# A change to a kernel

A Trainium2 kernel in Tile. Each change is traced through the code before it is run; then its result is given, and at the end why.

## The inputs

From the reference program:

~~~python
kernel_name = 'mk_gnn_preln_d1_gnn_r8_ce48a6'
_drawn_inputs = setup_inputs
def setup_inputs(seed: int=0):
    np.random.seed(seed)
    _w = jnp.asarray
    def _rec_inputs():
        import jax
        import jax.numpy as jnp
        _gk = jax.random.key(seed)
        x = -0.000202 + 1 * jax.random.normal(jax.random.fold_in(_gk, 1), (12500, 128), jnp.float32)
        src = jax.random.randint(jax.random.fold_in(_gk, 2), (400000,), 0, 12500, jnp.int32)
        dst = jax.random.randint(jax.random.fold_in(_gk, 3), (400000,), 0, 12500, jnp.int32)
        _o = jnp.argsort(dst, stable=True)
        src = src[_o]
        dst = dst[_o]
        edge_attr_32 = 0.000196303 + 1.00016 * jax.random.normal(jax.random.fold_in(_gk, 11), (400000, 32), jnp.float32)
        return (x, src, dst, edge_attr_32)
    x, src, dst, edge_attr_32 = _rec_inputs()
    def _L0_gnn_setup():
        import jax, jax.numpy as jnp
        import numpy as np
        N, E = (6250, 100000)
        ND, ED, OD = (128, 32, 128)
        key = jax.random.key(seed)
        ks = jax.random.split(key, 12)
        inp = {'x': jax.random.normal(ks[0], (N, ND), dtype=jnp.float32), 'ei': jax.random.randint(ks[1], (2, E), 0, N, dtype=jnp.int64), 'ea': jax.random.normal(ks[2], (E, ED), dtype=jnp.float32), 'w1': jax.random.normal(ks[3], (2 * ND + ED, OD), dtype=jnp.float32) / np.sqrt(2 * ND + ED), 'b1': jnp.zeros((OD,), dtype=jnp.float32), 'w2': jax.random.normal(ks[4], (OD, OD), dtype=jnp.float32) / np.sqrt(OD), 'b2': jnp.zeros((OD,), dtype=jnp.float32), 'w_ih': jax.random.normal(ks[5], (OD, 3 * ND), dtype=jnp.float32) / np.sqrt(OD), 'b_ih': jnp.zeros((3 * ND,), dtype=jnp.float32), 'w_hh': jax.random.normal(ks[6], (ND, 3 * ND), dtype=jnp.float32) / np.sqrt(ND), 'b_hh': jnp.zeros((3 * ND,), dtype=jnp.float32)}
        return inp
    _L0_gnn_all = _L0_gnn_setup()
    _L0_gnn_in = {k: v for k, v in _L0_gnn_all.items() if k in ('w1', 'b1', 'w2', 'b2', 'w_ih', 'b_ih', 'w_hh', 'b_hh')}
    del _L0_gnn_all
    return {'x': x, 'src': src, 'dst': dst, 'edge_attr_32': edge_attr_32, 'L0_gnn_w1': _L0_gnn_in['w1'], 'L0_gnn_b1': _L0_gnn_in['b1'], 'L0_gnn_w2': _L0_gnn_in['w2'], 'L0_gnn_b2': _L0_gnn_in['b2'], 'L0_gnn_w_ih': _L0_gnn_in['w_ih'], 'L0_gnn_b_ih': _L0_gnn_in['b_ih'], 'L0_gnn_w_hh': _L0_gnn_in['w_hh'], 'L0_gnn_b_hh': _L0_gnn_in['b_hh']}
def setup_inputs(seed=0):
    import zlib
    import numpy as np
    out = dict(_drawn_inputs(seed))
    spreads = {'L0_gnn_b1': (0.0, 0.1),
     'L0_gnn_b2': (0.0, 0.1),
     'L0_gnn_b_ih': (0.0, 0.766),
     'L0_gnn_b_hh': (0.0, 0.8)}
    factors = {}
    for name, (base, spread) in spreads.items():
        noise = np.random.default_rng([zlib.crc32(name.encode()), seed]).standard_normal(out[name].shape)
        drawn = base * np.exp(spread * noise) if base else spread * noise
        out[name] = jnp.asarray(drawn.astype(out[name].dtype))
    for name, factor in factors.items():
        out[name] = (out[name] * factor).astype(out[name].dtype)
    return out
~~~

## The kernel

This version passes the check below.

~~~python
from contextlib import ExitStack
import concourse.bass as bass
import concourse.tile as tile
from concourse import mybir
from concourse._compat import with_exitstack
from concourse.masks import make_identity
F32 = mybir.dt.float32
F16 = mybir.dt.float16
I32 = mybir.dt.int32
U8 = mybir.dt.uint8
BF16 = mybir.dt.bfloat16
ET = mybir.EngineType
AF = mybir.ActivationFunctionType
ALU = mybir.AluOpType
AX = mybir.AxisListType
N, E, D, DE = 12500, 400000, 128, 32
T = E // 128
SUP = 20
GRP = 4
GPS = SUP // GRP
SUP0 = T % SUP
NS = T // SUP + 1
W = 128 - DE
V = 36
LAST = N - W
NT = -(-N // 128)
NFULL = N // 128
BAT = (4,) + (8,) * 11 + (NFULL - 92, 1)
RAW = 20
GBUFS = 19
EARLY = 11
PLACE = 8
LOAD = 32
STEP = {"act": 4, "dve": 4, "sp": 2}
SPREAD = {"act": 30, "dve": 46, "sp": 12}
NR = 12672
H_AT = 16512
SCALE = 16.0
ROW = 512
FREE, HOLD = -1, -2
@with_exitstack
def tile_gnn(ctx: ExitStack, tc: tile.TileContext, x, src, srcT, dstT, eaT, w1, b1, w2T, b2,
             wih, bih, whh, bhh, out):
    nc = tc.nc
    ctx.enter_context(tc.manual_schedule())
    const = ctx.enter_context(tc.tile_pool(name="const", bufs=1))
    hT_all = const.tile([128, N], F32, name="hT_all")
    h_bytes = hT_all.bitcast(U8)
    gp = ctx.enter_context(tc.tile_pool(name="gp", bufs=GBUFS))
    p2 = ctx.enter_context(tc.tile_pool(name="p2", bufs=2))
    p4 = ctx.enter_context(tc.tile_pool(name="p4", bufs=8))
    p3i = ctx.enter_context(tc.tile_pool(name="p3i", bufs=3))
    early = ExitStack()
    ge = early.enter_context(tc.tile_pool(name="ge", bufs=EARLY, side="right"))
    ps2 = ctx.enter_context(tc.tile_pool(name="ps2", bufs=2, space=bass.MemoryType.PSUM))
    ps1 = ctx.enter_context(tc.tile_pool(name="ps1", bufs=1, space=bass.MemoryType.PSUM))
    dram = ctx.enter_context(tc.tile_pool(name="dram", bufs=1, space=bass.MemoryType.DRAM))
    groups = []
    def tiles(k):
        return (0 if k == 0 else SUP0 + (k - 1) * SUP, SUP0 + k * SUP)
    for k in range(NS):
        t, end = tiles(k)
        while t < end:
            n = min(GRP, end - t)
            groups.append((k, t, n))
            t += n
    NG = len(groups)
    first = {}
    last = {}
    for g, (k, t, n) in enumerate(groups):
        first.setdefault(k, g)
        last[k] = g
    JOBS0 = 2 * EARLY + GBUFS
    BEGIN = {"act": JOBS0, "dve": JOBS0, "sp": JOBS0}
    mode, order = {}, {}
    for m, n in SPREAD.items():
        order[m] = []
    for m, n in SPREAD.items():
        lo = BEGIN[m] + 30
        for i in range(n):
            g = lo + int((i + 0.5) * (NG - 4 - lo) / n)
            while g in mode:
                g += 1
            mode[g] = m
            order[m].append(g)
    CH = PLACE * SUP
    src_i = {}
    def indices(c):
        if c * CH < T:
            n = min(CH, T - c * CH)
            src_i[c] = p3i.tile([128, CH], I32, name="src_i")
            nc.sync.dma_start(src_i[c][:, :n], srcT[:, c * CH:c * CH + n])
    indices(0)
    NPL = -(-NS // PLACE)
    dst_i = {}
    def dst_tile(c):
        if c >= NPL:
            return
        t0, t1 = tiles(c * PLACE)[0], tiles(min(NS, (c + 1) * PLACE) - 1)[1]
        dst_i[c] = p3i.tile([128, PLACE * SUP], I32, name="dst_i", bufs=2)
        nc.sync.dma_start(dst_i[c][:, :t1 - t0], dstT[:, t0:t1])
    ident = const.tile([128, 128], F32, name="ident")
    make_identity(nc, ident)
    ident_bf = const.tile([128, 128], BF16, name="ident_bf")
    nc.vector.tensor_copy(ident_bf, ident)
    unscale = const.tile([128, 128], F16, name="unscale")
    nc.vector.tensor_scalar(unscale, ident, 1.0 / SCALE, None, op0=ALU.mult)
    iota = const.tile([128, V], F16, name="iota")
    nc.gpsimd.iota(iota, pattern=[[1, V]], base=0, channel_multiplier=0,
                   allow_small_or_imprecise_dtypes=True)
    A = dram.tile([N, 2 * D], F16, name="A")
    stats = [dram.tile([NT * 128, 1], F32, name=f"stats{i}") for i in range(2)]
    S = dram.tile([NR, D + 1], F32, name="S")
    G = {}
    def early_group(g):
        return g < EARLY or EARLY + GBUFS <= g < 2 * EARLY + GBUFS
    taker, rings = {}, {True: [], False: []}
    for g in range(NG):
        if g not in mode:
            ring = rings[early_group(g)]
            size = EARLY if early_group(g) else GBUFS
            taker[g] = ring[-size] if len(ring) >= size else -1
            ring.append(g)
    def gather(g):
        if g >= NG:
            return
        if g in mode:
            return
        k, t0, n = groups[g]
        pool = ge if early_group(g) else gp
        G[g] = pool.tile([128, GRP, D], F32, name="G")
        table = x if g < RAW else A
        rows = G[g] if g < RAW else G[g].bitcast(F16)
        for j in range(n):
            c, i = divmod(t0 + j, CH)
            nc.gpsimd.indirect_dma_start(
                out=rows[:, j, :], out_offset=None, in_=table,
                in_offset=bass.IndirectOffsetOnAxis(ap=src_i[c][:, i:i + 1], axis=0))
    for g in range(RAW):
        gather(g)
    def sub(k, j):
        shift = max(0, tiles(k)[0] * 128 * N // E - LAST)
        return min(max(j * GRP * 128 * N // E - 8 + shift, 0), W - V)
    offs = const.tile([128, 2, SUP], F32, name="offs")
    OHB = [[const.tile([128, GRP, W], F32, name=f"OH{j}_{i}") for i in range(2)]
           for j in range(GPS)]
    for j in range(GPS):
        for i, k in enumerate((1, NS - 1)):
            nc.vector.memset(offs[:, i, j * GRP:(j + 1) * GRP], float(sub(k, j)))
            nc.vector.memset(OHB[j][i], 0.0)
    w1a = const.tile([128, D], F32, name="w1a")
    nc.scalar.dma_start(w1a, w1[0:128, :])
    eps = const.tile([128, 1], F32, name="eps")
    nc.vector.memset(eps, 1e-5)
    ones = const.tile([1, 128], F32, name="ones")
    nc.vector.memset(ones, 1.0)
    brow = const.tile([33, 512], F32, name="brow")
    nc.vector.memset(brow, 0.0)
    TOT = [const.tile([128, 2 * W], F32, name=f"TOT{i}") for i in range(2)]
    DEG = [const.tile([33, 2 * W], F32, name=f"DEG{i}") for i in range(2)]
    for i in range(2):
        nc.vector.memset(TOT[i], 0.0)
        nc.vector.memset(DEG[i], 0.0)
        nc.vector.memset(DEG[i][32:33, :W], 1.0)
    def bn(pool, xs, P, n):
        b = pool.tile([128, SUP, 6], F32, name="bn")
        mv = pool.tile([128, SUP, 2], F32, name="mv")
        for j in range(n):
            nc.vector.bn_stats(b[:P, j, :], xs(j))
        for j in range(n):
            nc.vector.bn_aggr(mv[:P, j, :], b[:P, j, :])
        return mv
    def bn_sqrt(pool, mv, P, n):
        s = pool.tile([128, SUP], F32, name="s")
        nc.scalar.activation(s[:P, :n], mv[:P, :n, 1], AF.Sqrt, bias=eps[:P, :])
        return mv, s
    def bn_fin(pool, st, mvs, P, n):
        mv, s = mvs
        y = pool.tile([128, SUP], F32, name="y")
        nc.vector.reciprocal(y[:P, :n], s[:P, :n])
        v = pool.tile([128, SUP], F32, name="v")
        nc.vector.tensor_scalar(v[:P, :n], mv[:P, :n, 1], 1e-5, -0.5, op0=ALU.add, op1=ALU.mult)
        nc.vector.tensor_tensor(v[:P, :n], v[:P, :n], y[:P, :n], op=ALU.mult)
        nc.vector.tensor_tensor(v[:P, :n], v[:P, :n], y[:P, :n], op=ALU.mult)
        nc.vector.scalar_tensor_tensor(st[:P, :n, 0], v[:P, :n], 1.5, y[:P, :n],
                                       op0=ALU.add, op1=ALU.mult)
        nc.vector.scalar_tensor_tensor(st[:P, :n, 1], mv[:P, :n, 0], -1.0, st[:P, :n, 0],
                                       op0=ALU.mult, op1=ALU.mult)
    def relu_norm(o, xi, st):
        nc.scalar.activation(o, xi, AF.Relu, bias=st[:, 1:2], scale=st[:, 0:1])
    st_all = const.tile([128, NT, 2], F32, name="st_all")
    nc.vector.memset(st_all[:, NFULL, :], 0.0)
    with tc.tile_pool(name="pp", bufs=3) as pp:
        bats = [(sum(BAT[:b]), n) for b, n in enumerate(BAT)]
        xs = {}
        def PB(b):
            return 128 if bats[b][0] < NFULL else N - NFULL * 128
        def nodes(t, i0, n, P):
            return t[i0 * 128:i0 * 128 + n * P, :].rearrange("(i p) f -> p i f", p=P)
        def load(b):
            if b < len(bats):
                i0, n = bats[b]
                P = PB(b)
                xs[b] = pp.tile([128, 8, D], F32, name="xs", bufs=5)
                nc.sync.dma_start(xs[b][:P, :n, :], nodes(x, i0, n, P))
        mvs, asb = {}, {}
        def stat(b):
            if b < len(bats):
                i0, n = bats[b]
                mvs[b] = bn(pp, lambda j: xs[b][:PB(b), j, :], PB(b), n)
        def sqr(b):
            if b < len(bats):
                mvs[b] = bn_sqrt(pp, mvs[b], PB(b), bats[b][1])
        def fin(b):
            if b < len(bats):
                i0, n = bats[b]
                bn_fin(pp, st_all[:, i0:i0 + n, :], mvs.pop(b), PB(b), n)
        for b in range(5):
            load(b)
        w1b = const.tile([128, D], F32, name="w1b")
        nc.sync.dma_start(w1b, w1[128:256, :])
        wih_s = const.tile([128, 3 * D], F32, name="wih_s")
        nc.sync.dma_start(wih_s, wih)
        whh_s = const.tile([128, 3 * D], F32, name="whh_s")
        nc.sync.dma_start(whh_s, whh)
        w2T_s = const.tile([128, D], F32, name="w2T_s")
        nc.sync.dma_start(w2T_s, w2T)
        b2_s = const.tile([128, 1], F32, name="b2_s")
        nc.sync.dma_start(b2_s, b2.rearrange("(f o) -> f o", o=1))
        rows = const.tile([1, 6 * D + D], F32, name="rows")
        nc.sync.dma_start(rows[:, 0:384], bih.rearrange("(o f) -> o f", o=1))
        nc.sync.dma_start(rows[:, 384:768], bhh.rearrange("(o f) -> o f", o=1))
        nc.sync.dma_start(rows[:, 768:896], b1.rearrange("(o f) -> o f", o=1))
        RW = []
        for i in range(3):
            r = const.tile([128, D], F32, name=f"RW{i}")
            nc.sync.dma_start(r[W:128, :], w1[256:288, :])
            RW.append(r)
        indices(1)
        base_d = const.tile([1, NS - 1], I32, name="base_d")
        nc.sync.dma_start(base_d, dstT[0:1, SUP0::SUP])
        dst_tile(0)
        stat(0)
        sqr(0)
        fin(0)
        stat(1)
        sqr(1)
        chunks = [(b, c) for b, (i0, n) in enumerate(bats) for c in range(0, n, 4)]
        def chunk(q):
            b, c = chunks[q]
            i0, n = bats[b]
            return b, i0, c, min(n, c + 4), PB(b), (i0 + c) * 128
        pts, pas = {}, {}
        NC = len(chunks)
        for q in range(NC + 3):
            if q < NC:
                b, i0, c, e, P, n0 = chunk(q)
                if c == 0:
                    stat(b + 2)
                    fin(b + 1)
            if 1 <= q <= NC:
                b, i0, c, e, P, n0 = chunk(q - 1)
                pts[q - 1] = ps2.tile([128, 512], F32, name="oh")
                for j in range(c, e):
                    nc.tensor.transpose(pts[q - 1][:, (j - c) * P:(j - c + 1) * P],
                                        xs[b][:P, j, :], ident[:P, :P])
                if e == bats[b][1]:
                    load(b + 5)
            if q >= 3:
                b, i0, c, e, P, n0 = chunk(q - 3)
                if c == 0:
                    asb[b] = pp.tile([128, 8, 2 * D], F16, name="asb", bufs=2)
                hi, lo = asb[b][:P, c:e, :D], asb[b][:P, c:e, D:]
                pa = pas.pop(q - 3)[:P, :e - c, :]
                nc.scalar.activation(hi, pa, AF.Copy, scale=SCALE)
            if q < NC:
                b, i0, c, e, P, n0 = chunk(q)
                for j in range(c, e):
                    relu_norm(xs[b][:P, j, :], xs[b][:P, j, :], st_all[:P, i0 + j, :])
                if e == bats[b][1]:
                    sqr(b + 2)
            if 1 <= q <= NC:
                b, i0, c, e, P, n0 = chunk(q - 1)
                copy = nc.scalar.copy if q % 4 == 0 else nc.vector.tensor_copy
                copy(hT_all[:, n0:n0 + (e - c) * P], pts.pop(q - 1)[:, :(e - c) * P])
            if q >= 3:
                b, i0, c, e, P, n0 = chunk(q - 3)
                nc.vector.scalar_tensor_tensor(lo, pa, SCALE, hi, op0=ALU.mult,
                                               op1=ALU.subtract)
                if e == bats[b][1]:
                    nc.sync.dma_start(nodes(A, i0, e, P), asb[b][:P, :e, :])
            if 2 <= q <= NC + 1:
                b, i0, c, e, P, n0 = chunk(q - 2)
                pas[q - 2] = ps2.tile([128, GRP, D], F32, name="pre")
                for j in range(c, e):
                    nc.tensor.matmul(pas[q - 2][:P, j - c, :],
                                     hT_all[:, n0 + (j - c) * P:n0 + (j - c + 1) * P], w1a,
                                     start=True, stop=True)
        pt = ps2.tile([128, 512], F32, name="oh")
        stT = pp.tile([NT, 2, 128], F32, name="stT", bufs=1)
        for i in range(2):
            nc.tensor.transpose(pt[:NT, i * 128:(i + 1) * 128], st_all[:, :, i], ident)
        nc.vector.tensor_copy(stT.rearrange("i c p -> i (c p)"), pt[:NT, :256])
        for i in range(2):
            nc.sync.dma_start(stats[i].rearrange("(i p) o -> i (p o)", p=128), stT[:, i, :])
    p3 = ctx.enter_context(tc.tile_pool(name="p3", bufs=3, reuse_waits="tile"))
    base_f = const.tile([1, NS], F32, name="base_f")
    nc.vector.tensor_copy(base_f[:, 1:], base_d)
    nc.vector.memset(base_f[:, 0:1], 0.0)
    nc.vector.tensor_scalar(base_f, base_f, float(LAST), 0.0, op0=ALU.min, op1=ALU.max)
    base_i = const.tile([1, NS], I32, name="base_i")
    nc.vector.tensor_copy(base_i, base_f)
    base_b = const.tile([128, NS], F32, name="base_b")
    pm = ps1.tile([128, 512], F32, name="misc")
    nc.tensor.matmul(pm[:, :NS], ones, base_f, start=True, stop=True)
    nc.vector.tensor_copy(base_b, pm[:, :NS])
    dloc = const.tile([128, T], F16, name="dloc")
    lim = const.tile([128, 2, NPL], F32, name="lim")
    def place(c):
        if c >= NPL:
            return
        k0, k1 = c * PLACE, min(NS, (c + 1) * PLACE)
        t0, t1 = tiles(k0)[0], tiles(k1 - 1)[1]
        df = p2.tile([128, PLACE * SUP], F32, name="dst_f")
        nc.vector.tensor_copy(df[:, :t1 - t0], dst_i.pop(c)[:, :t1 - t0])
        if k0 == 0:
            nc.vector.tensor_copy(dloc[:, :SUP0], df[:, :SUP0])
        kb = max(k0, 1)
        tb = tiles(kb)[0]
        nc.vector.tensor_tensor(
            dloc[:, tb:t1].rearrange("p (k t) -> p k t", t=SUP),
            df[:, tb - t0:t1 - t0].rearrange("p (k t) -> p k t", t=SUP),
            base_b[:, kb:k1, None].to_broadcast([128, k1 - kb, SUP]), op=ALU.subtract)
        if k0 == 0:
            nc.vector.tensor_tensor(dloc[:, :SUP0], dloc[:, :SUP0], offs[:, 0, :SUP0],
                                    op=ALU.subtract)
        ke = min(k1, NS - 1)
        te = tb + (ke - kb) * SUP
        v = dloc[:, tb:te].rearrange("p (k t) -> p k t", t=SUP)
        nc.vector.tensor_tensor(v, v, offs[:, 0:1, :].to_broadcast([128, ke - kb, SUP]),
                                op=ALU.subtract)
        if ke < k1:
            nc.vector.tensor_tensor(dloc[:, te:t1], dloc[:, te:t1], offs[:, 1, :],
                                    op=ALU.subtract)
        nc.vector.tensor_reduce(lim[:, 0, c:c + 1], dloc[:, t0:t1], AX.X, ALU.max)
        nc.vector.tensor_reduce(lim[:, 1, c:c + 1], dloc[:, t0:t1], AX.X, ALU.min)
    place(0)
    dst_tile(1)
    b1b = const.tile([128, D], F32, name="b1b")
    pm = ps1.tile([128, 512], F32, name="nd")
    nc.tensor.matmul(pm[:, :D], ones, rows[:, 768:896], start=True, stop=True)
    nc.vector.tensor_copy(b1b, pm[:, :D])
    w2ih = const.tile([128, 3 * D], F32, name="w2ih")
    delta_r = const.tile([1, NS - 1], F32, name="delta_r")
    delta_c = const.tile([1, NS - 1], F32, name="delta_c")
    delta_i = const.tile([1, NS - 1], I32, name="delta_i")
    def node_setup():
        nc.vector.tensor_tensor(delta_r, base_f[:, 1:], base_f[:, :-1], op=ALU.subtract)
        nc.vector.tensor_scalar(delta_c, delta_r, float(W), 0.0, op0=ALU.min, op1=ALU.max)
        nc.vector.tensor_copy(delta_i, delta_c)
        pm = ps1.tile([128, 512], F32, name="nd")
        nc.tensor.matmul(pm[:, :384], w2T_s, wih_s, start=True, stop=True)
        nc.vector.tensor_copy(w2ih, pm[:, :384])
        pm = ps1.tile([128, 512], F32, name="misc")
        nc.tensor.matmul(pm[0:1, :384], b2_s, wih_s, start=True, stop=True)
        nc.vector.tensor_copy(brow[0:1, :384], pm[0:1, :384])
        nc.vector.tensor_tensor(rows[:, 0:256], rows[:, 0:256], rows[:, 384:640], op=ALU.add)
        nc.vector.tensor_copy(brow[32:33, 0:384], rows[:, 0:384])
        nc.vector.tensor_copy(brow[32:33, 384:512], rows[:, 640:768])
    flag = const.tile([1, 1], I32, name="flag")
    def check_windows():
        m = const.tile([128, 2], F32, name="lim1")
        nc.vector.tensor_reduce(m[:, 0:1], lim[:, 0, :], AX.X, ALU.max)
        nc.vector.tensor_reduce(m[:, 1:2], lim[:, 1, :], AX.X, ALU.min)
        bad = const.tile([128, 2], F32, name="bad")
        nc.vector.tensor_scalar(bad[:, 0:1], m[:, 0:1], float(V - 1), None, op0=ALU.is_gt)
        nc.vector.tensor_scalar(bad[:, 1:2], m[:, 1:2], 0.0, None, op0=ALU.is_lt)
        one = const.tile([128, 1], F32, name="one")
        nc.vector.tensor_tensor(one, bad[:, 0:1], bad[:, 1:2], op=ALU.max)
        pm = ps1.tile([128, 512], F32, name="misc")
        nc.tensor.transpose(pm[0:1, :128], one, ident)
        f = const.tile([1, 4], F32, name="flags")
        nc.vector.tensor_reduce(f[:, 0:1], pm[0:1, :128], AX.X, ALU.max)
        nc.vector.tensor_tensor(delta_r, delta_r, delta_c, op=ALU.not_equal)
        nc.vector.tensor_reduce(f[:, 1:2], delta_r, AX.X, ALU.max)
        nc.vector.tensor_scalar(f[:, 2:3], base_f[:, NS - 1:NS], float(LAST), None,
                                op0=ALU.not_equal)
        nc.vector.tensor_reduce(f[:, 3:4], f[:, 0:3], AX.X, ALU.max)
        nc.vector.tensor_copy(flag, f[:, 3:4])
    Ls, xw, hT, regs, dcol, OH, RT, HE, SEG = ({} for _ in range(9))
    def fetch(k):
        if k >= NS:
            return
        t0, t1 = tiles(k)
        Ls[k] = p3.tile([128, SUP * 128], F32, name="L", bufs=2)
        nc.sync.dma_start(Ls[k][W:128, :(t1 - t0) * 128], eaT[:, t0 * 128:t1 * 128])
    def fetch_window(k):
        if k >= NS:
            return
        b = nc.sync.value_load(base_i[0:1, k:k + 1], min_val=0, max_val=LAST)
        regs[k] = b
        xw[k] = p4.tile([W, D], F32, name="xw")
        nc.sync.dma_start(xw[k], x[bass.ds(b, W), :])
        dcol[k] = p4.tile([W, GPS], F32, name="dcol")
    def window(k):
        if k >= NS:
            return
        b = nc.scalar.value_load(base_i[0:1, k:k + 1], min_val=0, max_val=LAST)
        hT[k] = p4.tile([128, W], F32, name="hT")
        nc.scalar.copy(hT[k], hT_all[:, bass.ds(b, W)])
        yield
        pm = ps1.tile([128, 512], F32, name="misc")
        nc.tensor.matmul(pm[:W, :D], hT[k], w1b, start=True, stop=True)
        yield
        nc.vector.tensor_tensor(RW[k % 3][:W, :], pm[:W, :D], b1b[:W, :], op=ALU.add)
    def onehot(g):
        if g >= NG:
            return
        k, t0, n = groups[g]
        j = g - first[k]
        o = sub(k, j)
        if o != sub(1, j):
            nc.vector.memset(OHB[j][k % 2], 0.0)
        OH[g] = OHB[j][k % 2]
        nc.vector.tensor_tensor(
            OH[g][:, :n, o:o + V], dloc[:, t0:t0 + n, None].to_broadcast([128, n, V]),
            iota[:, None, :].to_broadcast([128, n, V]), op=ALU.is_equal)
    def raw_h(g):
        if g < RAW:
            for j in range(groups[g][2]):
                relu_norm(G[g][:, j, :], G[g][:, j, :], HE[g][:, j, :])
    def raw_stats(g):
        if g < RAW:
            n = groups[g][2]
            HE[g] = bn_sqrt(p2, bn(p2, lambda j: G[g][:, j, :], 128, n), 128, n)
    def raw_fin(g):
        if g < RAW:
            n = groups[g][2]
            st = p2.tile([128, GRP, 2], F32, name="st_raw", bufs=4)
            bn_fin(p2, st[:, :n, :], HE[g], 128, n)
            HE[g] = st
    PT, PP = {}, {}
    def flip(g):
        if g >= NG:
            return
        k, t0, n = groups[g]
        PT[g] = ps2.tile([128, 512], F32, name="oh")
        for j in range(n):
            nc.tensor.transpose(PT[g].bitcast(BF16)[:W, j * 128:(j + 1) * 128],
                                OH[g].bitcast(BF16)[:, j, 1::2], ident_bf)
    def unflip(g):
        if g >= NG:
            return
        k, t0, n = groups[g]
        c0 = (t0 - tiles(k)[0]) * 128
        nc.scalar.activation(Ls[k][:W, c0:c0 + n * 128], PT.pop(g).bitcast(BF16)[:W, :n * 128], AF.Copy,
                             accum_out=dcol[k][:, g - first[k]:g - first[k] + 1])
        if g < RAW:
            pt = ps1.tile([128, 512], F32, name="misc")
            for j in range(n):
                nc.tensor.transpose(pt[:, j * 128:(j + 1) * 128], G[g][:, j, :], ident)
            hT = p3.tile([128, 512], F32, name="hTe", bufs=2)
            nc.vector.tensor_copy(hT[:, :n * 128], pt[:, :n * 128])
            HE[g] = hT
    def pre(g):
        if g >= NG:
            return
        k, t0, n = groups[g]
        c0 = (t0 - tiles(k)[0]) * 128
        PP[g] = ps2.tile([128, GRP, D], F32, name="pre")
        rows = g not in HE
        if rows:
            parts = G.pop(g).bitcast(F16)
            for i in range(2):
                nc.tensor.matmul(PP[g][:, :n, :], unscale, parts[:, :n, i * D:(i + 1) * D],
                                 start=i == 0, stop=False)
        for j in range(n):
            nc.tensor.matmul(PP[g][:, j, :], Ls[k][:, c0 + j * 128:c0 + (j + 1) * 128],
                             RW[k % 3], start=not rows, stop=rows and j == n - 1)
            if not rows:
                nc.tensor.matmul(PP[g][:, j, :], HE[g][:, j * 128:(j + 1) * 128], w1a,
                                 start=False, stop=True)
    def relu(g):
        if g >= NG:
            return
        n = groups[g][2]
        RT[g] = p3.tile([128, GRP, D], F32, name="R", bufs=3)
        nc.scalar.activation(RT[g][:, :n, :], PP.pop(g)[:, :n, :], AF.Relu)
        G.pop(g, None)
        HE.pop(g, None)
    def seg(g):
        k, t0, n = groups[g]
        if g == first[k]:
            SEG[k] = ps2.tile([128, 512], F32, name="seg")
        for j in range(n):
            o = 0 if g == first[k] and j == 0 else sub(k, g - first[k])
            e = W if g == first[k] and j == 0 else o + V
            nc.tensor.matmul(SEG[k][:, o:e], RT[g][:, j, :], OH[g][:, j, o:e],
                             start=(g == first[k] and j == 0), stop=(g == last[k] and j == n - 1))
        RT.pop(g)
        OH.pop(g)
    def carry(k, pm):
        cur, prv = TOT[k % 2], TOT[(k + 1) % 2]
        dcur, dprv = DEG[k % 2], DEG[(k + 1) % 2]
        if k == 0:
            nc.vector.tensor_copy(cur[:, :W], SEG[k][:, :W])
            nc.vector.tensor_copy(dcur[0:1, :W], pm[0:1, :W])
        else:
            d = nc.vector.value_load(delta_i[0:1, k - 1:k], min_val=0, max_val=W)
            nc.vector.tensor_tensor(cur[:, :W], SEG[k][:, :W], prv[:, bass.ds(d, W)], op=ALU.add)
            nc.vector.tensor_tensor(dcur[0:1, :W], pm[0:1, :W], dprv[0:1, bass.ds(d, W)],
                                    op=ALU.add)
    def gates_mm(pn, S, dg, hT):
        nc.tensor.matmul(pn[:W, :], dg, brow, start=True, stop=False)
        yield
        nc.tensor.matmul(pn[:W, 0:256], hT, whh_s[:, 0:256], start=False, stop=False)
        nc.tensor.matmul(pn[:W, 384:512], hT, whh_s[:, 256:384], start=False, stop=False)
        yield
        nc.tensor.matmul(pn[:W, 0:384], S, w2ih, start=False, stop=True)
    def gates(pn, xi, hT=None, h=None):
        rz = p2.tile([W, 256], F32, name="rz")
        nc.scalar.activation(rz, pn[:W, 0:256], AF.Sigmoid)
        yield 3
        t = p2.tile([W, D], F32, name="t")
        nc.vector.tensor_tensor(t, rz[:, 0:128], pn[:W, 384:512], op=ALU.mult)
        yield 1
        nc.vector.tensor_tensor(t, t, pn[:W, 256:384], op=ALU.add)
        yield 2
        if h is None:
            h = pn[:W, 256:384]
            nc.tensor.transpose(h, hT, ident)
        nn = p2.tile([W, D], F32, name="nn")
        nc.scalar.activation(nn, t, AF.Tanh)
        yield 2
        d = p2.tile([W, D], F32, name="d")
        nc.vector.tensor_tensor(d, h, nn, op=ALU.subtract)
        yield FREE
        o = p2.tile([W, D], F32, name="o")
        nc.vector.tensor_tensor(o, xi, nn, op=ALU.add)
        yield 1
        nc.vector.tensor_tensor(d, d, rz[:, 128:256], op=ALU.mult)
        yield 1
        nc.vector.tensor_tensor(o, o, d, op=ALU.add)
        yield o
    def node(k):
        ng = last[k] - first[k] + 1
        ds1 = p2.tile([W, 1], F32, name="ds1")
        nc.vector.tensor_reduce(ds1, dcol[k][:, :ng], AX.X, ALU.add)
        yield 1
        pn = ps1.tile([128, 512], F32, name="nd")
        nc.tensor.matmul(pn[0:1, :W], ds1, ident[:W, :W], start=True, stop=True)
        yield 2
        carry(k, pn)
        yield 2
        yield HOLD
        pn = ps1.tile([128, 512], F32, name="nd")
        for _ in gates_mm(pn, TOT[k % 2][:, :W], DEG[k % 2][:, :W], hT[k]):
            yield 1
        yield 2
        for o in gates(pn, xw[k], hT=hT[k]):
            yield o if isinstance(o, int) else 0
        yield 8
        nc.sync.dma_start(out[bass.ds(regs[k], W), :], o)
    pj = []
    late = ExitStack()
    by_hand = [g for m in ("sp", "act", "dve") for g in order[m]]
    NJ = len(by_hand)
    NSP = len(order["sp"])
    place_of = const.tile([NJ, 2], F32, name="place_of")
    for i, (to_sp, to_others) in enumerate(((ROW, 4), (0, H_AT))):
        nc.vector.memset(place_of[:, i:i + 1], float(to_others))
        nc.vector.memset(place_of[:NSP, i:i + 1], float(to_sp))
    A_bytes = A.bitcast(U8).rearrange("n f -> (n f)")
    at = const.tile([NJ, GRP * 128], I32, name="at")
    def job_indices(r):
        t0 = groups[by_hand[r]][1]
        nc.sync.dma_start(at[r:r + 1, :], src[t0 * 128:(t0 + GRP) * 128].rearrange(
            "(o e) -> o e", o=1))
    def one_by_one(m, g):
        k, t0, n = groups[g]
        et = {"act": ET.Activation, "dve": ET.DVE, "sp": ET.SP}[m]
        r = by_hand.index(g)
        if m == "sp":
            G[g] = pj[0].tile([128, GRP, D], F32, name="G_sp")
            rows = G[g].bitcast(U8)
        else:
            HE[g] = pj[0].tile([128, GRP * 128], F32, name=f"HE_{m}")
            he = HE[g].bitcast(U8)
        for e0 in range(0, n * 128, LOAD):
            low, high = (0, ROW * (N - 1)) if m == "sp" else (H_AT, H_AT + 4 * (N - 1))
            _, vals = nc.values_load_multi_w_load_instructions(
                at[r:r + 1, e0:e0 + LOAD], engines=[et], min_val=low, max_val=high,
                skip_runtime_bounds_check_because="src holds numbers of nodes")
            for i, v in enumerate(vals):
                e = e0 + i
                if m == "act":
                    nc.scalar.copy(he[:, e * 4:e * 4 + 4], h_bytes[:, bass.ds(v - H_AT, 4)])
                elif m == "dve":
                    nc.vector.tensor_reduce(he[:, e * 4:e * 4 + 4],
                                            h_bytes[:, bass.ds(v - H_AT, 4), None],
                                            AX.X, ALU.max)
                else:
                    nc.sync.dma_start(rows[e % 128:e % 128 + 1, e // 128, :],
                                      A_bytes[bass.ds(v, ROW)].rearrange("(o f) -> o f", o=1))
                if i % STEP[m] == STEP[m] - 1:
                    yield
    jobs = {}
    for m, gl in order.items():
        start = BEGIN[m]
        for g in gl:
            end = g - (8 if m == "sp" else 4)
            jobs.setdefault(start, []).append((m, g, end - start))
            start = end
    live = {}
    PH = 4
    def run_jobs(g, phase):
        if g == JOBS0 and phase == 0:
            early.close()
            pj.append(late.enter_context(tc.tile_pool(name="pj", bufs=2, side="right")))
        if phase == 0:
            for m, q, span in jobs.get(g, ()):
                steps = groups[q][2] * 128 // STEP[m]
                live[m] = [one_by_one(m, q), g, span, steps, 0]
        for m, job in list(live.items()):
            it, start, span, steps, done = job
            want = -(-steps * ((g - start) * PH + phase + 1) // (span * PH))
            while job[4] < want:
                job[4] += 1
                if next(it, "end") == "end":
                    del live[m]
                    break
    asked = [RAW]
    def gathers(g):
        while asked[0] < NG and (asked[0] in mode or taker[asked[0]] < g + 2):
            gather(asked[0])
            asked[0] += 1
    def run(it):
        for _ in it:
            pass
    gathers(0)
    fetch_window(0)
    fetch(0)
    fetch_window(1)
    fetch(1)
    fetch_window(2)
    run(window(0))
    run(window(1))
    for g in range(6):
        if g < 5:
            onehot(g)
        raw_stats(g)
        if g >= 1:
            raw_fin(g - 1)
            raw_h(g - 1)
        if 4 <= g:
            pre(g - 4)
        if 1 <= g < 5:
            flip(g - 1)
        if 2 <= g < 5:
            unflip(g - 2)
    relu(0)
    nodes_left = []
    windows_left = []
    def step_nodes(g):
        late_by = len(nodes_left) - 2
        ahead = 0
        for q in list(nodes_left):
            it, wait, free = q
            if wait == HOLD:
                wait = HOLD if g < RAW - 6 or ahead else 0
            elif wait > 1 and late_by <= 0:
                wait -= 1
            else:
                wait = next(it, None)
                if wait is None:
                    nodes_left.remove(q)
                elif wait == FREE:
                    q[2], wait = True, 0
            q[1] = wait
            if not q[2]:
                ahead += 1
                if wait != HOLD or ahead == 2:
                    break
    for g in range(NG):
        k, t0, n = groups[g]
        j = g - first[k]
        gathers(g)
        if j == 0:
            if k == 1:
                fetch(2)
            fetch_window(k + 3)
            if k:
                windows_left.append(window(k + 1))
                nodes_left.append([node(k - 1), 0, False])
        if j == 3:
            fetch(k + 2)
        if j == 0 and k % PLACE == 1:
            indices(k // PLACE + 2)
        if j == 0 and k % PLACE == 3:
            place(k // PLACE + 1)
            dst_tile(k // PLACE + 2)
        if g == NG - 40:
            check_windows()
        for r in range(3 * g, min(3 * g + 3, NJ)):
            job_indices(r)
        if g == JOBS0 - 2:
            nc.vector.tensor_scalar(at, at, place_of[:, 0:1], place_of[:, 1:2],
                                    op0=ALU.mult, op1=ALU.add)
        def step(left):
            if next(left[0], "end") == "end":
                left.pop(0)
        def other(phase):
            run_jobs(g, phase)
            if windows_left and phase % 2 == 0:
                step(windows_left)
            for _ in range(max(1, 2 * len(nodes_left) - 3)):
                step_nodes(g)
        other(0)
        raw_fin(g + 5)
        raw_stats(g + 6)
        onehot(g + 5)
        flip(g + 4)
        raw_h(g + 5)
        other(1)
        unflip(g + 3)
        pre(g + 2)
        other(2)
        relu(g + 1)
        seg(g)
        if g == 0:
            node_setup()
        other(3)
    nodes_left.append([node(NS - 1), 0, False])
    for it, _, _ in nodes_left:
        run(it)
    late.close()
    fb = ctx.enter_context(tc.tile_pool(name="fb", bufs=1, side="right"))
    def general_setup():
        z = fb.tile([128, 11 * (D + 1)], F32, name="z")
        nc.vector.memset(z, 0.0)
        Sv = S.rearrange("(p r) f -> p (r f)", p=128)
        for i in range(9):
            nc.sync.dma_start(Sv[:, i * 11 * (D + 1):(i + 1) * 11 * (D + 1)], z)
        low = fb.tile([128, 128], F32, name="low")
        nc.gpsimd.iota(low, pattern=[[-1, 128]], base=0, channel_multiplier=1,
                       allow_small_or_imprecise_dtypes=True)
        nc.vector.tensor_scalar(low, low, 0.0, None, op0=ALU.is_gt)
        spare = fb.tile([128, 1], F32, name="spare")
        nc.gpsimd.iota(spare, pattern=[[1, 1]], base=N, channel_multiplier=1,
                       allow_small_or_imprecise_dtypes=True)
        return low, spare
    def rows_of(o, table, idx):
        nc.gpsimd.indirect_dma_start(
            out=o, out_offset=None, in_=table,
            in_offset=bass.IndirectOffsetOnAxis(ap=idx[:, 0:1], axis=0))
    def general_edges(i, low, spare):
        isrc = fb.tile([128, 1], I32, name="isrc")
        nc.sync.dma_start(isrc, srcT[:, bass.ds(i, 1)])
        idst = fb.tile([128, 1], I32, name="idst")
        nc.sync.dma_start(idst, dstT[:, bass.ds(i, 1)])
        ea = fb.tile([128, 128], F32, name="ea")
        nc.sync.dma_start(ea[W:128, :], eaT[:, bass.ds(i * 128, 128)])
        parts = fb.tile([128, 2 * D], F16, name="parts")
        rows_of(parts, A, isrc)
        xd = fb.tile([128, D], F32, name="xd")
        rows_of(xd, x, idst)
        sd = [fb.tile([128, 1], F32, name=f"sd{i}") for i in range(2)]
        for i in range(2):
            rows_of(sd[i], stats[i], idst)
        nc.scalar.activation(xd, xd, AF.Relu, bias=sd[1], scale=sd[0])
        pm = ps1.tile([128, 512], F32, name="misc")
        nc.tensor.transpose(pm[:, :D], xd, ident)
        hT = fb.tile([128, D], F32, name="hT")
        nc.vector.tensor_copy(hT, pm[:, :D])
        pn = ps1.tile([128, 512], F32, name="nd")
        nc.tensor.matmul(pn[:, :D], hT, w1b, start=True, stop=False)
        nc.tensor.matmul(pn[:, :D], ea[W:128, :], RW[0][W:128, :], start=False, stop=True)
        R = fb.tile([128, D + 1], F32, name="R1")
        ag = fb.tile([128, D], F32, name="ag")
        nc.vector.tensor_tensor(ag, parts[:, :D], parts[:, D:], op=ALU.add)
        nc.vector.scalar_tensor_tensor(ag, ag, 1.0 / SCALE, b1b, op0=ALU.mult, op1=ALU.add)
        nc.vector.tensor_tensor(ag, ag, pn[:, :D], op=ALU.add)
        nc.scalar.activation(R[:, :D], ag, AF.Relu)
        nc.vector.memset(R[:, D:D + 1], 1.0)
        df = fb.tile([128, 1], F32, name="df")
        nc.vector.tensor_copy(df, idst)
        dw = fb.tile([128, 128], F32, name="dw")
        nc.vector.tensor_copy(dw, df.to_broadcast([128, 128]))
        pm = ps1.tile([128, 512], F32, name="misc")
        nc.tensor.transpose(pm[:, :128], dw, ident)
        M = fb.tile([128, 128], F32, name="M")
        nc.vector.tensor_tensor(M, pm[:, :128], dw, op=ALU.is_equal)
        pn = ps1.tile([128, 512], F32, name="nd")
        nc.tensor.matmul(pn[:, :D + 1], M, R, start=True, stop=True)
        nc.vector.tensor_tensor(M, M, low, op=ALU.mult)
        cnt = fb.tile([128, 1], F32, name="cnt")
        nc.vector.tensor_reduce(cnt, M, AX.X, ALU.max)
        mv = fb.tile([128, 1], F32, name="mv1")
        nc.vector.tensor_tensor(mv, spare, df, op=ALU.subtract)
        nc.vector.tensor_tensor(mv, mv, cnt, op=ALU.mult)
        nc.vector.tensor_tensor(mv, mv, df, op=ALU.add)
        ito = fb.tile([128, 1], I32, name="ito")
        nc.vector.tensor_copy(ito, mv)
        sg = fb.tile([128, D + 1], F32, name="sg")
        rows_of(sg, S, idst)
        nc.vector.tensor_tensor(sg, sg, pn[:, :D + 1], op=ALU.add)
        nc.gpsimd.indirect_dma_start(
            out=S, out_offset=bass.IndirectOffsetOnAxis(ap=ito[:, 0:1], axis=0),
            in_=sg, in_offset=None)
    def general_nodes(sl):
        xn = fb.tile([W, D], F32, name="xn")
        nc.sync.dma_start(xn, x[sl, :])
        sn = fb.tile([W, 2], F32, name="sn")
        for i in range(2):
            nc.sync.dma_start(sn[:, i:i + 1], stats[i][sl, :])
        Sn = fb.tile([W, D + 1], F32, name="Sn")
        nc.sync.dma_start(Sn, S[sl, :])
        h = fb.tile([W, D], F32, name="hn")
        relu_norm(h, xn, sn)
        pm = ps1.tile([128, 512], F32, name="misc")
        nc.tensor.transpose(pm[:, 0:W], h, ident[:W, :W])
        nc.tensor.transpose(pm[:, 128:128 + W], Sn[:, :D], ident[:W, :W])
        nc.tensor.transpose(pm[0:1, 256:256 + W], Sn[:, D:D + 1], ident[:W, :W])
        hT = fb.tile([128, W], F32, name="hnT")
        nc.vector.tensor_copy(hT, pm[:, 0:W])
        ST = fb.tile([128, W], F32, name="SnT")
        nc.vector.tensor_copy(ST, pm[:, 128:128 + W])
        nc.vector.tensor_copy(DEG[0][0:1, :W], pm[0:1, 256:256 + W])
        pn = ps1.tile([128, 512], F32, name="nd")
        for _ in gates_mm(pn, ST, DEG[0][:, :W], hT):
            pass
        for o in gates(pn, xn, h=h):
            pass
        nc.sync.dma_start(out[sl, :], o)
    f = nc.values_load(flag[0:1, 0:1], min_val=0, max_val=1)
    with tc.If(f == 1):
        consts = general_setup()
        with tc.For_i(0, T, 1) as i:
            general_edges(i, *consts)
        with tc.For_i(0, N // W, 1) as i:
            general_nodes(bass.ds(i * W, W))
        general_nodes(slice(LAST, N))
_OUTS = [((12500, 128), 'float32')]
def kernel(**inputs):
    import numpy as _np
    import concourse.bacc as _bacc
    import concourse.tile as _tile
    from concourse import mybir as _mybir
    from concourse.bass_utils import run_bass_kernel_spmd as _run
    a = {k: _np.asarray(v) for k, v in inputs.items()}
    ins = {
        "x": a["x"],
        "src": a["src"],
        "srcT": a["src"].reshape(T, 128).T,
        "dstT": a["dst"].reshape(T, 128).T,
        "eaT": a["edge_attr_32"].T,
        "w1": a["L0_gnn_w1"],
        "b1": a["L0_gnn_b1"],
        "w2T": a["L0_gnn_w2"].T,
        "b2": a["L0_gnn_b2"],
        "wih": a["L0_gnn_w_ih"],
        "bih": a["L0_gnn_b_ih"],
        "whh": a["L0_gnn_w_hh"],
        "bhh": a["L0_gnn_b_hh"],
    }
    nc = _bacc.Bacc("TRN2", target_bir_lowering=False, num_devices=1)
    arrays, args = {}, []
    for name, v in ins.items():
        v = _np.ascontiguousarray(v)
        arrays[f"in_{name}"] = v
        args.append(nc.dram_tensor(f"in_{name}", v.shape, _mybir.dt.from_np(v.dtype),
                                   kind="ExternalInput").ap())
    for i, (shape, dtype) in enumerate(_OUTS):
        dt = _mybir.dt.from_np(_np.dtype(dtype))
        args.append(nc.dram_tensor(f"out_{i}", shape, dt, kind="ExternalOutput").ap())
    with _tile.TileContext(nc) as tc:
        tile_gnn(tc, *args)
    r = _run(nc, [arrays], core_ids=[0])
    return r.results[0]["out_0"]
~~~

## The check

Each version is built for the chip and then run in the instruction-level simulator with its race detector on. The run must end, and the outputs must be finite and agree with the reference within bounds. A version can fail by a data race, a semaphore race, a deadlock, NaN or inf, wrong values, a read of memory that it has not written, or a refusal by the build. The simulator fills memory that was never written with NaN and refuses most reads of bytes that still belong to an earlier tile. Tile gives a tile its slot at its first write; tiles of one tag take their slots in the order in which the code first writes them, while other ready work may be reordered; a deadlock over slots is found when the kernel is built.

## Change 1, to the kernel above

~~~diff
--- before.py
+++ after.py
@@ -8,6 +8,7 @@
 F16 = mybir.dt.float16
 I32 = mybir.dt.int32
 U8 = mybir.dt.uint8
+U16 = mybir.dt.uint16
 BF16 = mybir.dt.bfloat16
 ET = mybir.EngineType
 AF = mybir.ActivationFunctionType
@@ -32,9 +33,10 @@
 PLACE = 8
 LOAD = 32
 STEP = {"act": 4, "dve": 4, "sp": 2}
-SPREAD = {"act": 30, "dve": 46, "sp": 12}
+SPREAD = {"act": 41, "dve": 67, "sp": 13}
 NR = 12672
-H_AT = 16512
+RING = 8192
+H_AT = RING + 128
 SCALE = 16.0
 ROW = 512
 FREE, HOLD = -1, -2
@@ -566,12 +568,9 @@
     by_hand = [g for m in ("sp", "act", "dve") for g in order[m]]
     NJ = len(by_hand)
     NSP = len(order["sp"])
-    place_of = const.tile([NJ, 2], F32, name="place_of")
-    for i, (to_sp, to_others) in enumerate(((ROW, 4), (0, H_AT))):
-        nc.vector.memset(place_of[:, i:i + 1], float(to_others))
-        nc.vector.memset(place_of[:NSP, i:i + 1], float(to_sp))
     A_bytes = A.bitcast(U8).rearrange("n f -> (n f)")
     at = const.tile([NJ, GRP * 128], I32, name="at")
+    at16 = const.tile([NJ, GRP * 128], U16, name="at16")
     def job_indices(r):
         t0 = groups[by_hand[r]][1]
         nc.sync.dma_start(at[r:r + 1, :], src[t0 * 128:(t0 + GRP) * 128].rearrange(
@@ -589,7 +588,7 @@
         for e0 in range(0, n * 128, LOAD):
             low, high = (0, ROW * (N - 1)) if m == "sp" else (H_AT, H_AT + 4 * (N - 1))
             _, vals = nc.values_load_multi_w_load_instructions(
-                at[r:r + 1, e0:e0 + LOAD], engines=[et], min_val=low, max_val=high,
+                (at if m == "sp" else at16)[r:r + 1, e0:e0 + LOAD], engines=[et], min_val=low, max_val=high,
                 skip_runtime_bounds_check_because="src holds numbers of nodes")
             for i, v in enumerate(vals):
                 e = e0 + i
@@ -704,8 +703,8 @@
         for r in range(3 * g, min(3 * g + 3, NJ)):
             job_indices(r)
         if g == JOBS0 - 2:
-            nc.vector.tensor_scalar(at, at, place_of[:, 0:1], place_of[:, 1:2],
-                                    op0=ALU.mult, op1=ALU.add)
+            nc.vector.tensor_scalar(at16, at, 4.0, float(H_AT), op0=ALU.mult, op1=ALU.add)
+            nc.vector.tensor_scalar(at[:NSP, :], at[:NSP, :], float(ROW), None, op0=ALU.mult)
         def step(left):
             if next(left[0], "end") == "end":
                 left.pop(0)
@@ -863,7 +862,8 @@
         "whh": a["L0_gnn_w_hh"],
         "bhh": a["L0_gnn_b_hh"],
     }
-    nc = _bacc.Bacc("TRN2", target_bir_lowering=False, num_devices=1)
+    nc = _bacc.Bacc("TRN2", target_bir_lowering=False, num_devices=1,
+                    dynamic_dma_scratch_size=RING)
     arrays, args = {}, []
     for name, v in ins.items():
         v = _np.ascontiguousarray(v)
~~~

### Trace

1. The diff, hunk by hunk.
 - A name `U16` is added.
 - `SPREAD` goes from 30/46/12 to 41/67/13, which changes `mode`, `order`, `taker`, `by_hand`, `NJ` and `jobs`.
 - `RING = 8192` is added, and `H_AT` goes from 16512 to 8320.
 - `place_of` goes, and a const tile `at16`, `[NJ, 512]` U16, comes.
 - `one_by_one` loads from `at` for "sp" and from `at16` for "act" and "dve".
 - At `g == JOBS0 - 2` one `tensor_scalar` becomes two: `at` to `at16` over all rows, then `at[:NSP]` in place.
 - The builder receives `dynamic_dma_scratch_size=RING`.

2. The counts. T = 400000/128 = 3125, SUP0 = 5, NS = 157. Window 0 has groups of 4 and 1; the other 156 have five groups of 4. NG = 2 + 780 = 782. JOBS0 = 2*11 + 19 = 41, and `lo` = 71. NJ = 41 + 67 + 13 = 121, where it was 88. `at` and `at16` have 121 partitions, within 128. Every hand group is at or above 71, so n = 4 in each.

3. Does U16 hold the scaled numbers? The largest is 4*12499 + 8320 = 58316, below 65536, and the fp32 arithmetic of VectorE is exact below 2^24. With 16512 it would have been 66508, which is why the base moves. The SP rows reach 512*12499 = 6399488, below 2^24 too. The offset `v - H_AT` runs from 0 to 49996, and 49996 + 4 = 50000 bytes is exactly the row of `hT_all`. The ranges fit.

4. Are the new operands legal? `at16` and `at` are both SBUF tiles starting at partition 0, with 512 elements each, and VectorE converts integers. The second instruction, on `at[:NSP, :]`, writes bytes that the first reads; Tile tracks that write after read, and both stand on VectorE in that order. `by_hand` puts "sp" first, so rows 0 to 12 are exactly the SP rows. Rows 13 to 120 of `at` stay unscaled, and only `at16` is loaded for them. The removed `place_of` has no reader left.

5. Does the smaller ring starve the gathers? Each indirect DMA on `nc.gpsimd` moves 128 rows, so it emits on the order of 128 descriptor pairs of 16 bytes each. The Trainium skill's hang-debugging page names too many descriptors for the carveout as a cause of hangs. At 8192 bytes on each of 16 partitions a ring would hold about 8192 descriptors, many gathers deep. How the builder divides the scratch is not printed, but no single gather comes near it. Space: 8192 bytes per partition are freed, `at16` takes 1024 and `place_of` returned a little, so the pressure falls.

6. Are the rows of `at` all loaded before they are scaled? The loads are
 `for r in range(3 * g, min(3 * g + 3, NJ)): job_indices(r)`,
 three rows per trip, and right after them stands `if g == JOBS0 - 2`.
 - g = 0: r = 0, 1, 2.
 - g = 20: r = 60, 61, 62.
 - g = 39: r = 117, 118, 119. Then JOBS0 - 2 = 39 holds, and both `tensor_scalar` instructions are issued.
 - g = 40: range(120, min(123, 121)) gives r = 120, so `job_indices(120)` is issued after the scaling.
 Before the change NJ = 88, and the last row, 87, was loaded at g = 29. Now 40 trips up to g = 39 cover 120 rows, and there are 121.

7. Does anything else write row 120 before trip 39? `at` is a fresh const tile; the only writes in the code are `job_indices`, one row each, and the in-place scaling of rows 0 to 12. No memset covers it. The instruction `nc.vector.tensor_scalar(at16, at, 4.0, float(H_AT), ...)` takes the whole tile, so it reads 512 int32 words of partition 120 that were never written. Tile orders accesses by program order: the later DMA into `at[120]` becomes a write after this read, and no reordering can put it first.

8. What becomes of row 120 afterwards? `by_hand[120]` is the last "dve" group: g = 71 + int(66.5*707/67) = 772, unless taken and moved by one. Its job runs `values_load_multi_w_load_instructions(at16[120:121, ...])` and reads `h_bytes[:, bass.ds(v - H_AT, 4), None]`. The late DMA fills `at`, not `at16`, so the numbers there come from unwritten bytes. A fill of all ones, for instance, reads as -1 and gives 8316, an offset of -4 before the tile; a large pattern lands at a clipped value beyond 49996. So even if the first read were let through, the addresses are bad and the runtime bounds check is skipped.

9. Remaining places: job spans. The first dve group is 71 + int(0.5*707/67) = 76, so its span is 72 - 41 = 31; later dve groups are 10 or 11 apart, act about 17, sp about 54. All spans are positive. With `bufs=2` in `pj`, a third dve job starts at q2 - 4, at least 6 after q1, while `pre(q1)` is issued in trip q1 - 2; the slot's readers are issued earlier, so no cycle arises.

10. Gather slots. Groups in `mode` are skipped in both `gather` and `taker`, and `taker` is the group `size` back within its own ring. `gathers` asks only when `taker < g + 2`, whose last read, in `pre` or `relu`, is already issued. The early groups 30 to 40 lie below 71 and are untouched by the new spread. This part stands.

11. Weighing. The arithmetic, the dtype range, the slots and the ring hold up on the printed lines. The scaling at trip 39 covers 121 rows of which 120 are loaded, on every schedule, and that read comes well before the hand jobs start at trip 41. The forecast is a read of never-written memory at that `tensor_scalar`; wrong values or an out-of-range address in group 772 would be the follow-on if it were let through.

Verdict before the run: it reads memory that it has not written, or goes out of bounds (chance of passing: 3 in 100).

### Result

The version read memory that it had not written, or went out of bounds.

~~~text
RuntimeError: Attempt to read data for sbuf tensor at_1318 (id: 176) accessed memory that's partially uninitialized
~~~

## Trying a fix

Steps 6 and 7 found it: tensor `at_1318` in the message is `at`, whose row 120 is loaded at g = 40, after the scaling at g = 39. All 121 rows must precede that read; four loads per trip supply this and leave the scaling ahead of the jobs.

~~~diff
--- before.py
+++ after.py
@@ -701,5 +701,5 @@
         if g == NG - 40:
             check_windows()
-        for r in range(3 * g, min(3 * g + 3, NJ)):
+        for r in range(4 * g, min(4 * g + 4, NJ)):
             job_indices(r)
         if g == JOBS0 - 2:
~~~

Four rows per trip put row 120 at g = 30, nine trips before both scalings, so every word of `at` is written before it is read. The patch adds no tile and no DMA in total. The remaining risk is what the first fault hid: register loads from a U16 tile, the ring of 8192 bytes and the denser hand jobs. The ranges and spans found in steps 3, 9 and 10 favour a pass. Chance of passing: 85 in 100.

The patched version passed the check.

The run confirms that loading row 120 before trip 39 removes the refusal; the patched version was not run on a chip. The patch cures the fault: the data dependence is now real, and nothing of the change is given up. Four rows per trip only issue the loads earlier. Scaling at `g == JOBS0 - 1`, untested, would also follow the last load and precede the jobs.

## Why change 1 failed

The deciding rule comes from the check's description: never-written memory may as a rule not be read. Tile keeps the late load behind the earlier read, as step 7 traced. Before the change, 88 rows were complete in trip 29.

A chip would be harmed too (not run): row 120 of `at16` is computed once, from leftover bytes, so group 772's job fetches wrong elements unless those bytes happen to hold the right numbers.

The trace in hindsight. The forecast was right, by the real cause. Step 6 decided it; step 7 found no other writer.

Step 9 is false in "later dve groups are 10 or 11 apart" and "at least 6 after q1". A VectorE group that lands on an occupied 614 moves to 615, and the next is 624, so a gap of 9 occurs (and 12 before it), and the job after 624's starts in trip 620, 5 after 615. The conclusion stands, since `pre(615)` is issued in trip 613.

Step 10 is false in "whose last read, in `pre` or `relu`, is already issued". `relu` only drops the handle; a raw group's tile is last read by the transposes in `unflip`. The call `gathers(0)` before the loop also asks for groups 30 and 31, whose takers are 0 and 1, before the reads of those are issued. Both stand in the passing kernel too, so the step's conclusion holds.

Step 5 guessed at the ring's capacity in descriptors. Step 8 guessed at the fill and at clipping; its second fault has the same root, and the patched version lacks it. The pass settles the slots when the kernel is built, and the ring size and U16 range for the simulator only.

To carry over. When a change raises the number of rows loaded a few per loop trip, recount the trip that loads the last row against the fixed trip whose instruction reads the whole tile.
